# A change to a kernel

A Trainium2 kernel in raw Bass. Each change is traced through the code before it is run; then its result is given, and at the end why.

## The inputs

From the reference program:

~~~python
kernel_name = 'mk_early_fusion_d1_tok_img768_r4_2cabc1'
~~~

The reference program's inputs, by name, type and shape:

~~~text
x: float32 [8, 3, 96, 96]
txt: float32 [8, 512, 192]
L0_tok_W: float32 [192, 768]
L0_tok_b: float32 [192]
L0_attn_Wq: float32 [192, 192]
L0_attn_Wk: float32 [192, 192]
L0_attn_Wv: float32 [192, 192]
L0_attn_Wo: float32 [192, 192]
L0_attn_gammas: float32 [3]
L0_attn_gn_weight: float32 [192]
L0_attn_gn_bias: float32 [192]
L0_ffn_router_w: float32 [16, 192]
L0_ffn_w1: float32 [192, 3072]
L0_ffn_w2: float32 [3072, 192]
~~~

## The kernel

This version passes the check below. Parts that the changes do not touch are left out, as marked.

~~~python
import math
from contextlib import ExitStack
import concourse.bass as bass
from concourse import mybir
F32 = mybir.dt.float32
F32R = mybir.dt.float32r
ALU = mybir.AluOpType
ACT = mybir.ActivationFunctionType
AX = mybir.AxisListType
P = 128
B = 8
D = 192
IMG = 36
TXT = 512
L = IMG + TXT
NT = -(-L // P)
LAST = L - (NT - 1) * P
HALF = L // 2
H = 3
HD = D // H
KT = 6
EPS = 1e-5
NEG = -3.0e38
SUMS = 64
KEY_LAST = SUMS + NT - 1
LX = (NT - 1) * P + KEY_LAST
WIDTH = [LX - I * P for I in range(NT)]
OFF = [sum(WIDTH[:I]) for I in range(NT)]
PW = sum(WIDTH)
E = 16
EW = [128] * 8 + [256] * 8
TILE_E = [e for e in range(E) for _ in range(EW[e] // P)]
NW = len(TILE_E)
LAST_OF = [max(k for k in range(NW) if TILE_E[k] == e) for e in range(E)]
TOPK = 8
W1_SHARE = NW * P // B
W2_PART = 3
W2_PARTS = NW // W2_PART
TOKENS = B * L
TW = 512
WIDTHS = [512] * 2 + [480] * 7
NTT = len(WIDTHS)
FROM = [sum(WIDTHS[:t]) for t in range(NTT)]
SEG = 4
U_BANK = 3
QK_W, V_W, O_W, R_W = 512, D, D, E
AW = QK_W + V_W + O_W + R_W
DECAY_L = 127 + L + 1
def rows(I):
    return P if I < NT - 1 else LAST
def width(t):
    return WIDTHS[t]
def down_banks(t):
    return 4 if t % 2 else 6
def up_bank(j):
    return j % 2 if j < NW else j % 3
X_BANKS = (6, 1)
QK_BANKS = (4, 6, 1, 3)
SCORE_BANKS = [(2, 4), (0, 5), (2, 6)]
V_BANKS = ((4, NT - 1, 1), (0, 0, 2), (1, 2, 2))
PT_BANKS = [(1, 3, 2, 6), (1, 3, 0, 4), (0, 7, 5, 6)]
O_BANKS = (5, 3, 7)
WO_BANKS = (5, 4, 0)
GN_BANK = 0
TILE_ORDER = (0, 1, 4, 2, 3)
LAST_PT1 = (1, 3, 0, 6)
LAST_PT2 = (4, 5, 4, 5)
LAST_WO = {5: (2, 7, 6), 6: (4, 5, 2), 7: (4, 5, 2)}
LAST_GN = {6: 5, 7: 3}
LAST_O = 2
ATTEND_TILES = ((0, 3, 4), (1, 2))
ATTEND_W = (2 * P + LAST, 2 * P)
ATTEND_AT = {0: 0, 3: P, 4: 2 * P, 1: ATTEND_W[0], 2: ATTEND_W[0] + P}
PT_AT = {4: 0, 2: L, 3: L + 3 * P, 1: L + 7 * P, 0: L + 9 * P}
def score_at(hh, I):
    two_banks, third = SCORE_BANKS[hh]
    if I in (2, 3):
        return 512 * third + (I - 2) * (L - 2 * P)
    return 512 * two_banks + {0: 0, 1: L, 4: L + L - P}[I]
def nth(b, per, k):
    return b * per + k
def early_fusion(nc, patches, txt, tok_w, tok_b, gammas, gn_w, gn_b, attn_w, w1, w2, out):
    ctx = ExitStack()
    staging = ExitStack()
    def sb(name, shape, dt=F32, scope=ctx):
        return scope.enter_context(nc.sbuf_tensor(name, shape, dt))
    def sem(name):
        return ctx.enter_context(nc.semaphore(name))
    with ctx:
# ... lines 90 to 108 left out
        ps = ctx.enter_context(nc.psum_tensor("ps", [P, 8, 512], F32))
        psf = ps[:, :, :].rearrange("p b n -> p (b n)")
        def sg(name, shape, dt=F32):
            return sb(name, shape, dt, staging)
        aw_raw = sg("aw_raw", [P, 2, AW])
# ... lines 114 to 132 left out
        decay, xn, xa_hi, xa_lo, xb, q01_hi, q01_lo, k01_hi, k01_lo, q2, k2_hi, k2_lo, sc0, sc1, pr1 = both[0]
# ... lines 134 to 173 left out
        decay_rows = nc.dram_tensor("decay_rows", [H, P * DECAY_L], F32).ap()
        comb_dram = nc.dram_tensor("comb_dram", [E, TOKENS], F32).ap()
        h_dram = nc.dram_tensor("h_dram", [TOKENS, D], F32).ap()
# ... lines 177 to 186 left out
        qk_done, qk_hi, qk_lo = sem("qk_done"), sem("qk_hi"), sem("qk_lo")
# ... lines 188 to 191 left out
        pt_done, pt_copied = sem("pt_done"), sem("pt_copied")
        o_done, o_copied = sem("o_done"), sem("o_copied")
# ... lines 194 to 210 left out
        def apart(eng, name):
            eng.sem_inc(tick[name], 1)
        def iterations(body):
            for b in range(B):
                body(b, tail=b > 0, later=b > 1, more=b < B - 1, ahead=b < B - 2)
        LB = B - 1
        STEPS = NTT * NW
        def tokens(ap, b, I):
            return ap[:rows(I), bass.ds(b, 1), I, :].rearrange("p a d -> p (a d)")
        @block.sync
        def _(sp):
            def load_h(b0, b1, s):
                src = txt[b0:b1]
                sp.dma_start(h[IMG:P, b0:b1, 0, :], src[:, 0:P - IMG, :].rearrange("b p d -> p b d")).then_inc(s, 16)
                for I in range(1, NT - 1):
                    lo = I * P - IMG
                    sp.dma_start(h[:, b0:b1, I, :], src[:, lo:lo + P, :].rearrange("b p d -> p b d")).then_inc(s, 16)
                sp.dma_start(h[0:LAST, b0:b1, NT - 1, :], src[:, TXT - LAST:TXT, :].rearrange("b p d -> p b d")).then_inc(s, 16)
            sp.dma_start(gam[:, :], gammas.partition_broadcast(P)).then_inc(ld_gam, 16)
            for i in range(2):
                part = slice(i * KT // 2, (i + 1) * KT // 2)
                sp.dma_start(pat[:, part, :], patches[:, part, :]).then_inc(ld_pat[i], 16)
                sp.dma_start(tokw[:, part, :], tok_w[:, part, :]).then_inc(ld_pat[i], 16)
            sp.dma_start(tokb[:, :], tok_b).then_inc(ld_pat[1], 16)
            load_h(0, 1, ld_h0)
# ... lines 236 to 245 left out
            def store_ct(t):
                n = width(t)
                sp.wait_ge(ct_copied, t + 1)
                sp.dma_start(comb_dram[:, FROM[t]:FROM[t] + n], ct[:, 0:n]).then_inc(ct_stored, 16)
            def store_h(u):
                sp.wait_ge(wo_added, nth(u, 3, 3))
                dst = h_dram[bass.ds(u * L, L), :]
                src = h[:, bass.ds(u, 1), :, :].rearrange("p a t d -> p (a t) d")
                sp.dma_start(dst[0:(NT - 1) * P, :].rearrange("(t p) d -> p t d", p=P), src[:, 0:NT - 1, :]).then_inc(h_stored, 16)
                sp.dma_start(dst[(NT - 1) * P:L, :], src[0:LAST, NT - 1, :]).then_inc(h_stored, 16)
            def by_segment(ap, t):
                return ap[FROM[t]:FROM[t] + width(t), :].rearrange("(g p) d -> p g d", g=SEG)
            def load_res(t):
                if t >= 3:
                    sp.wait_ge(out_stored[t % 3], 16 * (t // 3))
                r = width(t) // SEG
                sp.dma_start(res[t % 3][:r, :, :], by_segment(h_dram, t)).then_inc(ld_res[t % 3], 16)
            def load_w2(p):
                if p >= 2:
                    sp.wait_ge(w2_split, p - 1)
                sp.dma_start(w2_raw[p % 2], w2[:, p * W2_PART:(p + 1) * W2_PART, :]).then_inc(ld_w2[p % 2], 16)
            def body(b, tail, later, more, ahead):
                if not more:
                    sp.wait_ge(h_stored, 32 * (B - 3))
                    for t in range(3):
                        load_res(t)
                sp.wait_ge(w1_split, nth(b, 1, 1))
                if more:
                    sp.dma_start(w1_raw, w1[:, :, bass.ds((b + 1) * W1_SHARE, W1_SHARE)]).then_inc(ld_w1, 16)
                else:
                    load_w2(0)
                    load_w2(1)
                if later and more:
                    store_h(b - 2)
            iterations(body)
            def gates(t, first, end):
                n = width(t)
                for e in range(first, end):
                    last = LAST_OF[(e - 4) % E] + 1
                    if e >= 4:
                        sp.wait_ge(gated, nth(t, NW, last))
                    elif t:
                        sp.wait_ge(gated, nth(t - 1, NW, last))
                    src = comb_dram[e, FROM[t]:FROM[t] + n].partition_broadcast(P)
                    sp.dma_start(gate[e % 4][:, 0:n], src).then_inc(ld_gate[e % 4], 16)
            def store_out(t):
                sp.wait_ge(out_ready, t + 1)
                r = width(t) // SEG
                sp.dma_start(by_segment(out_rows, t), res[t % 3][:r, :, :]).then_inc(out_stored[t % 3], 16)
# ... lines 295 to 330 left out
        def _(pool):
# ... lines 332 to 351 left out
            def rstd_of(b, var_sem, rs, m2, ve, nmean, ready, n=NT):
                pool.wait_ge(var_sem, nth(b, 1, 1))
                pool.tensor_tensor(rs[:, :], ve[:, :], neg_half[:, 0:n], ALU.pow)
                pool.tensor_tensor(nmean[:, :], zeros[:, 0:n], m2[:, :, 0], ALU.subtract)
                pool.drain()
                pool.tensor_tensor(nmean[:, :], nmean[:, :], rs[:, :], ALU.mult).then_inc(ready, 1)
            def twice(normed, n, dst, ready):
                pool.wait_ge(normed, n)
                apart(pool, "pool")
                pool.tensor_copy(dst[:, :, D:256], dst[:, :, P:D]).then_inc(ready, 1)
            def norm_next(b):
                pool.drain()
                pool.wait_ge(xt_done, nth(b - 1, 2, 2))
                apart(pool, "pool")
                for I in range(NT):
                    r = rows(I)
                    pool.tensor_scalar(xn[:r, I, 0:D], tokens(h, b, I), rstd[:r, I:I + 1], nmr[:r, I:I + 1], ALU.mult, ALU.add)
                pool.drain()
                pool.tensor_copy(xn[:, :, D:256], xn[:, :, P:D]).then_inc(xn_ready, 1)
            def norm_second():
                r = width(1) // SEG
                pool.wait_ge(ld_res[1], 16)
                apart(pool, "pool")
                for g in range(SEG):
                    pool.tensor_scalar(xn2[:r, g, 0:D], res[1][:r, g, :], rstdb[:r, g:g + 1], nmrb[:r, g:g + 1], ALU.mult, ALU.add)
                pool.drain()
                pool.tensor_copy(xn2[:, :, D:256], xn2[:, :, P:D]).then_inc(xn2_ready, 1)
# ... lines 379 to 406 left out
            def y_values(t):
# ... lines 408 to 417 left out
                for i, (p0, lo, hi) in enumerate(((0, y01_lo, y01_hi), (HD, y2, y2))):
                    if i:
                        pool.drain()
                    pool.tensor_tensor(lo[p0:P, :], o[p0:P, i, :], hi[p0:P, :], ALU.subtract).then_inc(y_lo, 1)
                pool.drain()
            def second_rstd(t):
                rstd_of(t, ln2_var, rstdb, mvb, vepsb, nmrb, ln2_rstd, SEG)
            def second_twice(t):
                twice(ln2_normed, t + 1 if t == 0 else t, xn2, xn2_ready)
            def split_w2(p):
# ... lines 428 to 435 left out
                pool.tensor_tensor(w2_r[:, part, HD:P], raw[:, :, P + HD:256], w2_r[:, part, HD:P],
                                   ALU.subtract).then_inc(w2_split, 1)
            def body(b, tail, later, more, ahead):
                if not more:
                    second_rstd(0)
                    second_twice(0)
                if b == 0:
                    rstd_of(1, ln1_var, rstd, mv, veps, nmr, ln1_rstd)
                if more:
                    norm_next(b + 1)
                if ahead:
                    pool.drain()
                    rstd_of(b + 2, ln1_var, rstd, mv, veps, nmr, ln1_rstd)
                halve_w1(b)
                if tail and more:
                    gn_coefficients(b - 1)
                    y_values(b - 1)
                if not more:
                    second_rstd(1)
                    pool.drain()
                    pool.wait_ge(x2t_done, 2)
                    norm_second()
# ... lines 458 to 468 left out
        def _(sc_eng):
            a = sc_eng
            def copy(dst, src):
                return a.activation(dst, src, ACT.Copy)
            a.wait_ge(ld_aw, 16)
            copy(aw_hi[:, :, :], aw_raw[:, :, :]).then_inc(aw_hi_ready, 1)
            a.wait_ge(emb_done, 1)
            a.activation(emb[:, 0, :], ps[:, 0, 0:B * IMG], ACT.Identity, bias=tokb[:, 0:1])
            a.activation(emb[0:HD, 1, :], ps[0:HD, 1, 0:B * IMG], ACT.Identity, bias=tokb[0:HD, 1:2]).then_inc(emb_copied, 1)
            def round_router():
                a.wait_ge(aw_lo_ready, 1)
                for i, w in enumerate((aw_hi, aw_lo)):
                    last = copy(rw[:, :, i, :], w[:, :, QK_W + V_W + O_W:AW])
                last.then_inc(rw_ready, 1)
            def second_norm(t, segs=range(SEG)):
                r = width(t) // SEG
                if 0 in segs:
                    a.wait_ge(ln2_rstd, t + 1)
                for g in segs:
                    last = a.activation(xn2[:r, g, 0:D], res[t % 3][:r, g, :], ACT.Identity, bias=nmrb[:r, g:g + 1],
                                        scale=rstdb[:r, g:g + 1])
                if SEG - 1 in segs:
                    last.then_inc(ln2_normed, 1)
            def norm_apply(b, rs, nmean, rs_ready, dst, normed, tiles=range(NT)):
                a.wait_ge(rs_ready, nth(b, 1, 1))
                for I in tiles:
                    r = rows(I)
                    last = a.activation(dst[:r, I, 0:D], tokens(h, b, I), ACT.Identity, bias=nmean[:r, I:I + 1],
                                        scale=rs[:r, I:I + 1])
                last.then_inc(normed, 1)
            def x_hi(b, c):
                a.wait_ge(xt_ext, nth(b, 2, c + 1))
                at = 512 * X_BANKS[c]
                copy((xa_hi, xb)[c][:, :], psf[:, at:at + LX]).then_inc(xt_hi, 1)
            def halves(bank):
                return ps[:, bank:bank + 2, 0:HALF]
            def two(ap):
                return ap.rearrange("p (a n) -> p a n", a=2)
            def scale_probs(b):
                a.wait_ge(den_ready, nth(b, 1, 1))
                for I in range(2):
                    t = pr[0][:, OFF[I]:OFF[I] + WIDTH[I]]
                    last = a.activation(t, t, ACT.Copy, scale=inv_den[0][:, I:I + 1])
                last.then_inc(probs_scaled, 1)
            def qk_round(b, tiles):
                for i, (dst, bank) in enumerate(zip((q01_hi, q2, k01_hi, k2_hi), QK_BANKS)):
                    if i not in tiles:
                        continue
                    a.wait_ge(qk_done, nth(b, 4, i + 1))
                    copy(two(dst[:, :]), halves(bank)).then_inc(qk_hi, 1)
            def v_copy(b, parts):
                for i, (bank, t0, n) in enumerate(V_BANKS):
                    if i not in parts:
                        continue
                    r = P if n == 2 else KEY_LAST
                    a.wait_ge(v_done, nth(b, 3, i + 1))
                    src = ps[:r, bank, 0:256 * n].rearrange("p (t d) -> p t d", t=n)
                    copy(v[:r, t0:t0 + n, :], src[:, :, 0:D]).then_inc(v_copied, 1)
            def exps(b, hh, tiles=range(NT)):
                s = hh % 2
                if hh == 0 and not (isinstance(b, int) and b == 0):
                    a.wait_ge(pt_done, nth(b - 1, 4 * H, 4 * H))
                for I in tiles:
                    if I == 0:
                        a.wait_ge(nm_ready, nth(b, 2 * H, 2 * hh + 1))
                    elif I == 1:
                        a.wait_ge(nm_ready, nth(b, 2 * H, 2 * hh + 2))
                        a.activation(zero_score[s][:, :], nm[s][:, :], ACT.Exp)
                    r = rows(I)
                    cols = slice(OFF[I], OFF[I] + WIDTH[I])
                    last = a.activation(pr[s][:r, cols], sc[s][:r, cols], ACT.Exp, bias=nm[s][:r, I:I + 1],
                                        accum_out=row_sum[s][:r, I:I + 1])
                    if I == NT - 1:
                        last.then_inc(exp_done, 1)
            def pt_copy(b, hh, groups=(0, 1, 2, 3), banks=None):
                for g in groups:
                    bank = (banks or PT_BANKS[hh])[g]
                    a.wait_ge(pt_done, nth(b, 4 * H, 4 * hh + g + 1))
                    if g == 0:
                        dst = two(pt[:KEY_LAST, 0:2 * ATTEND_W[0]])[:, :, 0:2 * P]
                        last = copy(dst, two(ps[:KEY_LAST, bank, :]))
                    elif g == 1:
                        copy(pt[:KEY_LAST, 2 * P:2 * P + LAST], ps[:KEY_LAST, bank, 0:LAST])
                        last = copy(pt[:, PT_AT[2]:PT_AT[2] + 3 * P], ps[:, bank, P:4 * P])
                    elif g == 2:
                        last = copy(pt[:, PT_AT[3]:PT_AT[3] + 4 * P], ps[:, bank, :])
                    else:
                        last = copy(pt[:, PT_AT[1]:PT_AT[1] + 3 * P], ps[:, bank, 0:3 * P])
                    last.then_inc(pt_copied, 1)
            def o_copy(b, hh, bank):
                a.wait_ge(o_done, nth(b, 3, hh + 1))
# ... lines 560 to 562 left out
                for half, n in enumerate(ATTEND_W):
                    for p in ((0,), (HD,), (0, HD))[hh]:
                        last = copy(ot[b % 2][p:p + HD, hh // 2, at:at + n], ps[HD * half:HD * half + HD, bank, 0:n])
                    at += n
                last.then_inc(o_copied, 1)
            def y_of(dst, t, i):
                return a.activation(dst, ot[t % 2][:, i, :], ACT.Identity, bias=gshift[:, i:i + 1], scale=gscale[:, i:i + 1])
            def y_round(t, i):
                if i == 0:
                    a.wait_ge(y_coeff, nth(t, 1, 1))
                    a.wait_ge(wo_done, nth(t - 1, 3, 3))
                y_of((y01_hi, y2)[i][:, :], t, i)
            def y_whole(t, i):
                y_of(ot[t % 2][:, i, :], t, i).then_inc(y_hi, 1)
            def x2_round(t, c, bank=U_BANK):
                n = width(t)
                a.wait_ge(x2t_done, nth(t, 2, c + 1))
                copy(x2[t % 2][:, 2 * c, 0:n], ps[:, bank, 0:n]).then_inc(x2_hi, 1)
            def logits_exp(t):
                r = width(t) // SEG
                a.wait_ge(l_sub, t + 1)
                a.activation(lexp[:r, :, :], lsub[:r, :, :], ACT.Exp).then_inc(l_exp, 1)
            def comb_copy(t, bank=U_BANK):
                n = width(t)
                a.wait_ge(ct_done, t + 1)
                if t:
                    a.wait_ge(ct_stored, 16 * t)
                copy(ct[:, 0:n], ps[0:E, bank, 0:n]).then_inc(ct_copied, 1)
            def body(b, tail, later, more, ahead):
                t = b - 1
                qk_round(b, (0, 1))
                if tail:
                    scale_probs(t)
                qk_round(b, (2, 3))
                if tail:
                    pt_copy(t, 2)
                if not more:
                    second_norm(0)
                exps(b, 0)
                v_copy(b, (0,))
                exps(b, 1, (0,))
                v_copy(b, (1,))
                exps(b, 1, (1,))
                v_copy(b, (2,))
                if not more:
                    x2_round(0, 0, 5)
                    x2_round(0, 1, 4)
                exps(b, 1, (2, 3, 4))
                pt_copy(b, 0)
                if tail:
                    o_copy(t, 2, O_BANKS[2])
                exps(b, 2, (0,))
                if not more:
                    logits_exp(0)
                pt_copy(b, 1, banks=None if more else LAST_PT1)
                o_copy(b, 0, O_BANKS[0])
                if more:
                    x_hi(b + 1, 0)
                    x_hi(b + 1, 1)
                else:
                    comb_copy(0, 4)
                exps(b, 2, (1, 2, 3, 4))
                o_copy(b, 1, O_BANKS[1])
# ... lines 626 to 630 left out
            def gelu(j):
                n = width(j // NW)
                a.wait_ge(up_done, j + 1)
                if j >= 3:
                    a.wait_ge(act_lo_ready, j - 2)
                a.activation(act[j % 3][:, 0:n], ps[:, up_bank(j), 0:n], ACT.Gelu_apprx_tanh).then_inc(gelu_done, 1)
            def act_round(j):
                n = width(j // NW)
                a.wait_ge(gated, j + 1)
                if j >= 3:
                    a.wait_ge(down_done, j - 2)
                copy(act_hi[j % 3][:, 0:n], act[j % 3][:, 0:n]).then_inc(act_hi_ready, 1)
            def acc_copy(t):
                n = width(t)
                a.wait_ge(down_done, nth(t, NW, NW))
                if t:
                    a.wait_ge(outt_done, t)
                else:
                    a.wait_ge(y_lo, nth(LB, 2, 2))
                copy(out_a[:, 0:n], ps[:, down_banks(t), 0:n]).then_inc(acc_a_copied, 1)
            def beside_first(k):
                if k == 0:
# ... lines 653 to 706 left out
        def _(dve):
# ... lines 708 to 714 left out
            while n < L - 1:
                m = min(n, L - 1 - n)
                dve.drain()
                for hh in range(H):
                    last = dve.tensor_scalar(drow[:, hh, 128 + n:128 + n + m], drow[:, hh, 128:128 + m],
                                             drow[:, hh, 127 + n:128 + n], None, ALU.mult)
                n += m
            last.then_inc(decay_built, 1)
            dve.memset(mv[:, :, :], 1.0)
            dve.memset(xn[:, NT - 1, :], 0.0)
            dve.wait_ge(aw_hi_ready, 1)
            dve.tensor_tensor(aw_lo[:, :, :], aw_raw[:, :, :], aw_hi[:, :, :], ALU.subtract).then_inc(aw_lo_ready, 1)
            def norm_stats(b, s6, m2, ve, signal):
                norm_parts(b, s6)
                dve.drain()
                norm_join(s6, m2, ve, signal)
            def norm_parts(b, s6, tiles=range(NT)):
                for I in tiles:
                    dve.bn_stats(s6[:rows(I), I, :], tokens(h, b, I))
            def norm_join(s6, m2, ve, signal):
                for I in range(NT):
                    dve.bn_aggr(m2[:rows(I), I, :], s6[:rows(I), I, :])
                dve.drain()
                dve.tensor_scalar(ve[:, :], m2[:, :, 1], EPS, None, ALU.add).then_inc(signal, 1)
            def norm_share(b, rs, nmean, rs_ready, dst, normed):
                dve.wait_ge(rs_ready, nth(b, 1, 1))
                for I in range(NT):
                    r = rows(I)
                    for at, f0 in ((0, 0), (D, P)):
                        if at or I < DVE_TILES:
                            last = dve.tensor_scalar(dst[:r, I, at:at + D - f0], tokens(h, b, I)[:, f0:D],
                                                     rs[:r, I:I + 1], nmean[:r, I:I + 1], ALU.mult, ALU.add)
                last.then_inc(normed, 1)
            def image_tokens(i):
                return dve.tensor_copy(h[0:IMG, 2 * i:2 * i + 2, 0, :],
                                       ps[0:IMG, 2 + i, 0:2 * D].rearrange("p (b d) -> p b d", b=2))
# ... lines 751 to 762 left out
            for t in (0, 1):
                dve.memset(mx[t][:, :], 0.0)
                dve.memset(row_sum[t][:, :], 1.0)
            dve.memset(mvb[:, :, :], 1.0)
            dve.memset(vepsb[:, :], 1.0)
            for I in range(NT):
                dve.memset(lower_count[:, I:I + 1], float((P - 1) * I))
            def sub(dst, src, hi):
                return dve.tensor_tensor(dst, src, hi, ALU.subtract)
            def halves(bank, p0=0):
                return ps[p0:P, bank:bank + 2, 0:HALF]
            def two(ap):
                return ap.rearrange("p (a n) -> p a n", a=2)
            def x_ext(b):
                for i, bank in enumerate(X_BANKS):
                    dve.wait_ge(xt_done, nth(b, 2, i + 1))
                    dve.tensor_reduce(ps[:, bank + 1, SUMS:KEY_LAST],
                                      ps[:, bank, :].rearrange("p (t n) -> p t n", n=P), AX.X, ALU.add).then_inc(xt_ext, 1)
            def x_lo(b, chunks=(0, 1)):
                for c in chunks:
                    dve.wait_ge(xt_hi, nth(b, 2, c + 1))
                    at = 512 * X_BANKS[c]
                    if c == 0:
                        sub(xa_lo[:, :], psf[:, at:at + LX], xa_hi[:, :]).then_inc(xt_lo, 1)
                    else:
                        sub(xb[HD:P, :], psf[HD:P, at:at + LX], xb[HD:P, :]).then_inc(xt_lo, 1)
            def qk_rest(b, tiles):
                for i, (dst, hi) in enumerate(((q01_lo, q01_hi), (q2, q2), (k01_lo, k01_hi), (k2_lo, k2_hi))):
                    bank = QK_BANKS[i]
                    if i not in tiles:
                        continue
                    p0 = HD if dst is q2 else 0
                    dve.wait_ge(qk_hi, nth(b, 4, i + 1))
                    sub(two(dst[p0:P, :]), halves(bank, p0), two(hi[p0:P, :])).then_inc(qk_lo, 1)
            def apply_decay(b, hh):
                s = hh % 2
                for I in TILE_ORDER:
                    r, n = rows(I), L - P * I
                    if hh != 1 and I in (0, 2):
                        dve.wait_ge(s_done, nth(b, 4, hh + 1 + I // 2))
                        apart(dve, "dve")
                    at = score_at(hh, I)
                    dve.tensor_tensor_reduce(out=sc[s][:r, OFF[I]:OFF[I] + n], in0=psf[:r, at:at + n],
                                             in1=decay[:r, hh, 0:n], scale=1.0 / 8, scalar=0.0 if I else NEG,
                                             op0=ALU.mult, op1=ALU.max,
                                             accum_out=mx[s][:r, I:I + 1]).then_inc(decayed, 1)
                    if I in (0, 3):
                        dve.drain()
                        cols = slice(0, 1) if I == 0 else slice(1, NT)
                        dve.tensor_scalar(nm[s][:, cols], mx[s][:, cols], -1.0, None, ALU.mult).then_inc(nm_ready, 1)
# ... lines 813 to 827 left out
            def gn_stats(t, i):
                dve.wait_ge(o_copied, nth(t, 3, i + 2))
                for j in range(2):
                    dve.bn_stats(gst[:, i, 6 * j:6 * j + 6], ot[t % 2][:, i, j * HALF:(j + 1) * HALF])
            def gn_partial(t):
                gn_stats(t, 1)
                dve.drain()
                for i in range(2):
                    dve.bn_aggr(gmv[:, i, :], gst[:, i, :])
                dve.drain()
                dve.tensor_tensor(gtmp[:, :], gmv[:, :, 0], gmv[:, :, 0], ALU.mult)
                dve.drain()
                dve.tensor_tensor(gmv[:, :, 1], gmv[:, :, 1], gtmp[:, :], ALU.add).then_inc(gn_part, 1)
# ... lines 841 to 851 left out
            def y_rest(t, parts=(0, 1)):
                for i in parts:
                    p0, lo, hi = ((0, y01_lo, y01_hi), (HD, y2, y2))[i]
                    dve.wait_ge(y_hi, nth(t, 2, i + 1))
                    sub(lo[p0:P, :], ot[t % 2][p0:P, i, :], hi[p0:P, :]).then_inc(y_lo, 1)
            def add_attention(t, banks, parts=(0, 1, 2)):
                for i in parts:
                    bank, t0, n = banks[i], 2 * i, (2, 2, 1)[i]
                    r = P if n == 2 else LAST
                    dve.wait_ge(wo_done, nth(t, 3, i + 1))
                    dst = h[:r, bass.ds(t, 1), t0:t0 + n, :].rearrange("p a t d -> p (a t) d")
                    src = ps[:r, bank, 0:256 * n].rearrange("p (t d) -> p t d", t=n)[:, :, 0:D]
                    dve.tensor_tensor(dst, src, dst, ALU.add).then_inc(wo_added, 1)
                dve.drain()
            def second_norm(t):
                r = width(t) // SEG
                dve.wait_ge(ld_res[t % 3], 16 * (t // 3 + 1))
                if t == 1:
                    dve.wait_ge(ln2_normed, 1)
                elif t == 2:
                    dve.wait_ge(xn2_ready, 2)
                elif t:
                    dve.wait_ge(ln2_normed, t - 1)
                for g in range(SEG):
                    dve.bn_stats(st6b[:r, g, :], res[t % 3][:r, g, :])
                dve.drain()
                for g in range(SEG):
                    dve.bn_aggr(mvb[:r, g, :], st6b[:r, g, :])
                dve.drain()
                dve.tensor_scalar(vepsb[:r, :], mvb[:r, :, 1], EPS, None, ALU.add).then_inc(ln2_var, 1)
            def x2_rest(t, c, bank=U_BANK):
                n, dst = width(t), x2[t % 2]
                dve.wait_ge(x2_hi, nth(t, 2, c + 1))
                if c == 0:
                    sub(dst[:, 1, 0:n], ps[:, bank, 0:n], dst[:, 0, 0:n]).then_inc(x2_lo, 1)
                else:
                    sub(dst[HD:P, 2, 0:n], ps[HD:P, bank, 0:n], dst[HD:P, 2, 0:n]).then_inc(x2_lo, 1)
            def wide(ap, n):
                return ap.unsqueeze(2).broadcast_to([ap.shape[0], SEG, n])
            def router_shift(t, bank=U_BANK):
                r = width(t) // SEG
                dve.wait_ge(lg_done, t + 1)
                parts = ps[:r, bank, 0:SEG * 2 * E].rearrange("p (g i e) -> p g e i", g=SEG, i=2)
                dve.tensor_reduce(lsum[:r, :, :], parts, AX.X, ALU.add)
                dve.drain()
                dve.tensor_reduce(lmax[:r, :], lsum[:r, :, :], AX.X, ALU.max)
                dve.drain()
                dve.tensor_tensor(lsub[:r, :, :], lsum[:r, :, :], wide(lmax[:r, :], E), ALU.subtract).then_inc(l_sub, 1)
            def router_top(t):
                r = width(t) // SEG
                dve.wait_ge(l_exp, t + 1)
                apart(dve, "dve")
                for g in range(SEG):
                    dve.max(top[:r, g, :], lexp[:r, g, :])
            def router_left(t):
                r = width(t) // SEG
                dve.drain()
                for g in range(SEG):
                    dve.match_replace(left[:r, g, :], top[:r, g, :], lexp[:r, g, :], -1.0)
                dve.tensor_reduce(tsum[:r, :], top[:r, :, :], AX.X, ALU.add)
            def router_weights(t):
                r = width(t) // SEG
                dve.drain()
                dve.reciprocal(tinv[:r, :], tsum[:r, :])
                dve.tensor_scalar(left[:r, :, :], left[:r, :, :], 0.0, None, ALU.is_lt)
                dve.drain()
                dve.tensor_tensor(chosen[:r, :, :], left[:r, :, :], lexp[:r, :, :], ALU.mult)
                dve.drain()
                dve.tensor_tensor(comb[:r, :, :], chosen[:r, :, :], wide(tinv[:r, :], E), ALU.mult).then_inc(comb_ready, 1)
            def body(b, tail, later, more, ahead):
                t = b - 1
                if isinstance(b, int) and b == 0:
                    dve.wait_ge(ld_h, 16 * NT)
                qk_rest(b, (0, 1, 2, 3))
                if tail:
                    gn_stats(t, 0)
                if tail and ahead:
                    dve.wait_ge(ln1_rstd, nth(b, 1, 2))
                    norm_stats(b + 2, st6, mv, veps, ln1_var)
                if not more:
                    second_norm(0)
                if b == 0:
                    dve.wait_ge(ld_decay, 16)
                    dve.wait_ge(consts, 3)
                apply_decay(b, 0)
                apply_decay(b, 1)
                if not tail:
                    norm_stats(1, st6, mv, veps, ln1_var)
                normalise(b, 0)
                apply_decay(b, 2)
                if later and more:
                    add_attention(b - 2, WO_BANKS, (0,))
                if not more:
                    x2_rest(0, 0, 5)
                    x2_rest(0, 1, 4)
                normalise(b, 1)
                if later and more:
                    add_attention(b - 2, WO_BANKS, (1, 2))
                if not tail:
                    dve.wait_ge(ln1_rstd, 2)
                    norm_stats(2, st6, mv, veps, ln1_var)
                if not more:
                    router_shift(0, 4)
                if tail:
                    gn_partial(t)
                if more:
                    x_ext(b + 1)
                    x_lo(b + 1)
                else:
                    second_norm(1)
                    router_top(0)
                    router_left(0)
                    router_weights(0)
                if tail:
                    gn_variance(t, GN_BANK if more else LAST_GN[t])
                normalise(b, 2)
                if not more:
                    add_attention(b - 2, LAST_WO[b - 2])
# ... lines 970 to 972 left out
            def weigh(j):
                t, e = j // NW, TILE_E[j % NW]
                n = width(t)
                dve.wait_ge(gelu_done, j + 1)
                dve.wait_ge(ld_gate[e % 4], 16 * (t * (E // 4) + e // 4 + 1))
                dve.tensor_tensor(act[j % 3][:, 0:n], act[j % 3][:, 0:n], gate[e % 4][:, 0:n], ALU.mult).then_inc(gated, 1)
            def act_rest(j):
                n = width(j // NW)
                dve.wait_ge(act_hi_ready, j + 1)
                sub(act_lo[j % 3][:, 0:n], act[j % 3][:, 0:n], act_hi[j % 3][:, 0:n]).then_inc(act_lo_ready, 1)
            def acc_copy(t):
                n = width(t)
                dve.wait_ge(down_done, nth(t, NW, NW))
                if t:
                    dve.wait_ge(outt_done, t)
                dve.tensor_copy(out_r[:, 0:n], ps[:, down_banks(t) + 1, 0:n]).then_inc(acc_r_copied, 1)
            def add_out(t):
# ... lines 990 to 996 left out
                dve.drain()
                dve.tensor_tensor(hb[:r, :, P:D], rest[:, :, 0:HD], out_t[:r, :, :], ALU.add).then_inc(out_ready, 1)
            def beside_first(k):
                if k == 2:
# ... lines 1001 to 1059 left out
        def _(pe):
            def mm(dst, w, x, start, stop):
                return pe.matmul(dst, w, x, start=start, stop=stop)
            def series(dst, pairs):
                for i, (w, x) in enumerate(pairs):
                    last = mm(dst, w, x, i == 0, i == len(pairs) - 1)
                return last
# ... lines 1067 to 1082 left out
            def weights(c0, c1):
                return aw_hi[:, 0, c0:c1], aw_lo[:, 0, c0:c1], aw_hi[:, 1, c0:c1], aw_lo[:, 1, c0:c1]
            def x_transpose(b):
                if isinstance(b, int) and b == 0:
                    pe.wait_ge(first_normed, 2)
                else:
                    pe.wait_ge(xn_ready, nth(b - 1, 1, 1))
                    if b >= 2:
                        pe.wait_ge(o_copied, nth(b - 2, 3, 3))
                for c in range(2):
                    if c == 1 and b:
                        pe.wait_ge(pt_copied, nth(b - 1, 4 * H, 4 + 1))
                    for I in range(NT):
                        bank, at = (X_BANKS[c], I * P) if I < NT - 1 else (X_BANKS[c] + 1, 0)
                        last = pe.transpose(ps[:, bank, at:at + P], xn[:, I, c * P:(c + 1) * P], ident[:, :])
                    last.then_inc(xt_done, 1)
            def qk(b, tail):
                for i in range(4):
                    tile, bank = (0, 2, 1, 3)[i], QK_BANKS[i]
                    if i == 0 and tail:
                        pe.wait_ge(o_copied, nth(b - 1, 3, 1))
                    if i == 3:
                        if tail:
                            pe.wait_ge(o_copied, nth(b - 1, 3, 2))
                        pe.wait_ge(qk_lo, nth(b, 4, 1))
                    ah, al, bh, bl = weights(tile * P, (tile + 1) * P)
                    passes = ((ah, xa_hi, xt_hi, 1), (al, xa_hi, None, 0), (ah, xa_lo, xt_lo, 1), (bh, xb, xt_lo, 2), (bl, xb, None, 0))
                    for p, (w, x, written, k) in enumerate(passes):
                        if i == 0 and written:
                            pe.wait_ge(written, nth(b, 2, k))
                        for n in range(2):
                            last = mm(ps[:, bank + n, 0:HALF], w, x[:, n * HALF:(n + 1) * HALF], p == 0, p == len(passes) - 1)
                    last.then_inc(qk_done, 1)
            def values(b):
                ah, al, bh, bl = weights(QK_W, QK_W + V_W)
                for bank, t0, n in V_BANKS:
                    pe.wait_ge(decayed, nth(b, NT * H, NT + 3 if n == 2 else NT))
                    for i in range(n):
                        I = t0 + i
# ... lines 1122 to 1124 left out
                                      [(xa_hi[:, c], ah), (xa_hi[:, c], al), (xa_lo[:, c], ah), (xb[:, c], bh), (xb[:, c], bl)])
                    last.then_inc(v_done, 1)
            def score_parts(hh, I):
                at = score_at(hh, I)
                cuts = (0, 512, L) if I == 0 else (I * P, L)
                return [(psf[:rows(I), at + m0 - I * P:at + m1 - I * P], m0, m1) for m0, m1 in zip(cuts, cuts[1:])]
            def scores_pair(b, tail):
                pe.wait_ge(qk_lo, nth(b, 4, 4))
                if tail:
                    pe.wait_ge(pt_copied, nth(b - 1, 4 * H, 2 * 4 + 1))
                passes = ((q01_hi, k01_hi), (q01_hi, k01_lo), (q01_lo, k01_hi))
                for I in TILE_ORDER:
                    if I == 2 and tail:
                        pe.wait_ge(pt_copied, nth(b - 1, 4 * H, 2 * 4 + 3))
                    q = slice(I * P, I * P + rows(I))
                    for both in zip(score_parts(0, I), score_parts(1, I)):
                        for i, (a_, b_) in enumerate(passes):
                            for hh, (dst, m0, m1) in enumerate(both):
                                g = slice(HD * hh, HD * hh + HD)
                                last = mm(dst, a_[g, q], b_[g, m0:m1], i == 0, i == len(passes) - 1)
                    if I in (4, 3):
                        last.then_inc(s_done, 1)
            def scores_third(b):
                pe.wait_ge(decayed, nth(b, NT * H, 3))
                for I in TILE_ORDER:
                    q = slice(I * P, I * P + rows(I))
                    for dst, m0, m1 in score_parts(2, I):
                        last = series(dst, [(q2[:, q], k[:, m0:m1]) for k in (k2_hi, k2_lo)])
                    if I in (4, 3):
                        last.then_inc(s_done, 1)
            def gn_sums(t, bank=GN_BANK):
                pe.wait_ge(gn_part, nth(t, 1, 1))
                mm(ps[:, bank, GN_AT:GN_AT + 4], head_mean[:, :], gmv[:, :, :].rearrange("p i k -> p (i k)"), True, True).then_inc(gn_sum, 1)
            def project(t, banks):
# ... lines 1159 to 1171 left out
            def probs_transpose(b, hh, groups=(0, 1, 2, 3), banks=None):
                s = hh % 2
                def tile(bank, at, I, J):
                    n, src = (P if J < NT - 1 else KEY_LAST), OFF[I] + (J - I) * P
                    return pe.transpose(ps[:n, bank, at:at + P], pr[s][:, src:src + n], ident[:, :])
                for g in groups:
                    bank = (banks or PT_BANKS[hh])[g]
                    if g == 0:
                        pe.wait_ge(probs_ready, nth(b, H, hh + 1))
                        if hh == 2:
                            pe.wait_ge(probs_scaled, nth(b, 1, 1))
                        for i, I in enumerate((0, 3, 1, 2)):
                            last = tile(bank, i * P, I, NT - 1)
                    elif g == 1:
                        tile(bank, 0, NT - 1, NT - 1)
                        for I in range(3):
                            last = tile(bank, (I + 1) * P, I, 2)
                    elif g == 2:
                        for i, I in enumerate((0, 3, 1, 2)):
                            last = tile(bank, i * P, I, 3)
                    else:
                        for I in range(2):
                            tile(bank, I * P, I, 1)
                        last = tile(bank, 2 * P, 0, 0)
                    last.then_inc(pt_done, 1)
            def attend(b, hh, bank):
                c = slice(hh * HD, hh * HD + HD)
                for J, copied in ((4, 2), (2, 2), (3, 3), (1, 4), (0, 4)):
                    pe.wait_ge(pt_copied, nth(b, 4 * H, 4 * hh + copied))
                    k, at = (KEY_LAST if J == NT - 1 else P), PT_AT[J]
                    for half, tiles in enumerate(ATTEND_TILES):
# ... lines 1203 to 1233 left out
            def comb_transpose(t, bank=U_BANK):
                r = width(t) // SEG
                pe.wait_ge(comb_ready, t + 1)
                for g in range(SEG):
                    last = pe.transpose(ps[0:E, bank, g * r:(g + 1) * r], comb[:r, g, :], ident[:r, :r])
                last.then_inc(ct_done, 1)
            def body(b, tail, later, more, ahead):
                t = b - 1
                qk(b, tail)
                if tail:
                    if t:
                        pe.wait_ge(gn_var, nth(t - 1, 1, 1))
                    probs_transpose(t, 2, (0,))
                    pe.wait_ge(qk_lo, nth(b, 4, 2))
                    probs_transpose(t, 2, (1, 2, 3))
                scores_pair(b, tail)
                if tail:
                    attend(t, 2, O_BANKS[2])
                scores_third(b)
                values(b)
                pe.wait_ge(decayed, nth(b, NT * H, 2 * NT))
                if not more:
                    x2_transpose(0, 0, 5)
                    pe.wait_ge(v_copied, nth(b, 3, 1))
                    x2_transpose(0, 1, 4)
                elif later:
                    pe.wait_ge(v_copied, nth(b, 3, 2))
                    project(b - 2, WO_BANKS)
                pe.wait_ge(v_copied, nth(b, 3, 3))
                probs_transpose(b, 0, (0,))
                pe.wait_ge(decayed, nth(b, NT * H, 2 * NT + 3))
                probs_transpose(b, 0, (1, 2))
                pe.wait_ge(decayed, nth(b, NT * H, 3 * NT))
                probs_transpose(b, 0, (3,))
                if not more:
                    logits(0, 4)
                elif later:
                    pe.wait_ge(wo_added, nth(b - 2, 3, 1))
                attend(b, 0, O_BANKS[0])
                probs_transpose(b, 1, (0, 1))
                if later and more:
                    pe.wait_ge(wo_added, nth(b - 2, 3, 3))
                probs_transpose(b, 1, (2, 3), None if more else LAST_PT1)
                if more:
                    x_transpose(b + 1)
                attend(b, 1, O_BANKS[1])
                if not more:
                    comb_transpose(0, 4)
                    pe.wait_ge(o_copied, nth(b, 3, 1))
                if tail:
                    gn_sums(t, GN_BANK if more else LAST_GN[t])
                if not more:
                    project(b - 2, LAST_WO[b - 2])
# ... lines 1287 to 1306 left out
            def down(j):
# ... lines 1308 to 1323 left out
                mm(ps[:, bank + 1, 0:n], w2_r[:, k, :], hi, first, False)
                mm(ps[:, bank + 1, 0:n], w2_r[:, k, :], lo, False, last_k).then_inc(down_done, 1)
            def out_transpose(t):
                r, bank = width(t) // SEG, down_banks(t)
                pe.wait_ge(acc_a_copied, t + 1)
                pe.wait_ge(acc_r_copied, t + 1)
                for g in range(SEG):
                    pe.transpose(ps[:r, bank, g * P:(g + 1) * P], out_a[:, g * r:(g + 1) * r], ident[:, :])
                    last = pe.transpose(ps[:r, bank + 1, g * P:(g + 1) * P], out_r[:, g * r:(g + 1) * r], ident[:, :])
                last.then_inc(outt_done, 1)
            def beside_first(k):
# ... lines 1335 to 1338 left out
                elif k == 1:
                    pe.wait_ge(pt_copied, nth(LB, 4 * H, 2 * 4 + 2))
                    probs_transpose(LB, 2, (2, 3), LAST_PT2)
                elif k == 2:
                    attend(LB, 2, LAST_O)
                elif k == 5:
                    pe.wait_ge(o_copied, nth(LB, 3, 3))
                    gn_sums(LB, LAST_GN[LB])
                elif k == 6:
# ... lines 1348 to 1388 left out
DVE_TILES = 2
GN_AT = 256
def _stack(np, wt):
    return np.ascontiguousarray(np.stack([wt[0:128], np.concatenate([wt[128:192], wt[128:192]])], axis=1))
def kernel(x, txt, L0_tok_W, L0_tok_b, L0_attn_Wq, L0_attn_Wk, L0_attn_Wv, L0_attn_Wo, L0_attn_gammas,
           L0_attn_gn_weight, L0_attn_gn_bias, L0_ffn_router_w, L0_ffn_w1, L0_ffn_w2):
    import concourse.bacc as bacc
    import numpy as np
    from concourse.bass_utils import run_bass_kernel_spmd
    f = lambda t: np.asarray(t)
    img = f(x).reshape(B, 3, 6, 16, 6, 16).transpose(1, 3, 5, 0, 2, 4).reshape(KT, P, B * IMG)
    wq, wk, wv, wo, wr = f(L0_attn_Wq).T, f(L0_attn_Wk).T, f(L0_attn_Wv).T, f(L0_attn_Wo).T, f(L0_ffn_router_w).T
    q2, k2 = wq[:, 128:], wk[:, 128:]
    attn = np.concatenate([wq[:, 0:128], wk[:, 0:128], q2, q2, k2, k2, wv, wo, wr], axis=1)
    w2 = f(L0_ffn_w2).reshape(NW, P, D).transpose(1, 0, 2)
    def columns(vec):
        return np.stack([vec[0:128], np.concatenate([vec[128:192], vec[128:192]])], axis=1)
    arrays = {
        "patches": img.transpose(1, 0, 2),
        "txt": f(txt),
        "tok_w": f(L0_tok_W).T.reshape(KT, P, D).transpose(1, 0, 2),
        "tok_b": columns(f(L0_tok_b)),
        "gammas": f(L0_attn_gammas),
# ... lines 1412 to 1419 left out
    args = [nc.dram_tensor(n, a.shape, F32, kind="ExternalInput").ap() for n, a in arrays.items()]
    out = nc.dram_tensor("out", (B, L, D), F32, kind="ExternalOutput").ap()
# ... lines 1422 to 1425 left out
~~~

## The check

Each version is built for the chip and then run in the instruction-level simulator with its race detector on. The run must end, and the outputs must be finite and agree with the reference within bounds. A version can fail by a data race, a semaphore race, a deadlock, NaN or inf, wrong values, a read of memory that it has not written, or a refusal by the build. The simulator fills memory that was never written with NaN and refuses most reads of bytes that still belong to an earlier tile.

## Change 1, to the kernel above

~~~diff
--- before.py
+++ after.py
@@ -43,7 +43,7 @@
 FROM = [sum(WIDTHS[:t]) for t in range(NTT)]
 SEG = 4
 U_BANK = 3
-QK_W, V_W, O_W, R_W = 512, D, D, E
+QK_W, V_W, O_W, R_W = 3 * P, D, D, E
 AW = QK_W + V_W + O_W + R_W
 DECAY_L = 127 + L + 1
 def rows(I):
@@ -55,10 +55,10 @@
 def up_bank(j):
     return j % 2 if j < NW else j % 3
 X_BANKS = (6, 1)
-QK_BANKS = (4, 6, 1, 3)
+QK_BANKS = (4, 6, 1)
 SCORE_BANKS = [(2, 4), (0, 5), (2, 6)]
 V_BANKS = ((4, NT - 1, 1), (0, 0, 2), (1, 2, 2))
-PT_BANKS = [(1, 3, 2, 6), (1, 3, 0, 4), (0, 7, 5, 6)]
+PT_BANKS = [(1, 3, 2, 6), (1, 3, 0, 4), (0, 3, 4, 5)]
 O_BANKS = (5, 3, 7)
 WO_BANKS = (5, 4, 0)
 GN_BANK = 0
@@ -500,8 +500,6 @@
                 a.wait_ge(xt_ext, nth(b, 2, c + 1))
                 at = 512 * X_BANKS[c]
                 copy((xa_hi, xb)[c][:, :], psf[:, at:at + LX]).then_inc(xt_hi, 1)
-            def halves(bank):
-                return ps[:, bank:bank + 2, 0:HALF]
             def two(ap):
                 return ap.rearrange("p (a n) -> p a n", a=2)
             def scale_probs(b):
@@ -510,12 +508,11 @@
                     t = pr[0][:, OFF[I]:OFF[I] + WIDTH[I]]
                     last = a.activation(t, t, ACT.Copy, scale=inv_den[0][:, I:I + 1])
                 last.then_inc(probs_scaled, 1)
-            def qk_round(b, tiles):
-                for i, (dst, bank) in enumerate(zip((q01_hi, q2, k01_hi, k2_hi), QK_BANKS)):
-                    if i not in tiles:
-                        continue
-                    a.wait_ge(qk_done, nth(b, 4, i + 1))
-                    copy(two(dst[:, :]), halves(bank)).then_inc(qk_hi, 1)
+            def qk_round(b, part):
+                dst, p0, i = ((q01_hi[:, :], 0, 0), (q2[0:HD, :], 0, 1), (k2_hi[HD:P, :], HD, 1), (k01_hi[:, :], 0, 2))[part]
+                a.wait_ge(qk_done, nth(b, 3, i + 1))
+                src = ps[p0:p0 + dst.shape[0], QK_BANKS[i]:QK_BANKS[i] + 2, 0:HALF]
+                copy(two(dst), src).then_inc(qk_hi, 1)
             def v_copy(b, parts):
                 for i, (bank, t0, n) in enumerate(V_BANKS):
                     if i not in parts:
@@ -590,12 +587,15 @@
                 copy(ct[:, 0:n], ps[0:E, bank, 0:n]).then_inc(ct_copied, 1)
             def body(b, tail, later, more, ahead):
                 t = b - 1
-                qk_round(b, (0, 1))
+                qk_round(b, 0)
+                qk_round(b, 1)
                 if tail:
                     scale_probs(t)
-                qk_round(b, (2, 3))
+                for part in (2, 3):
+                    qk_round(b, part)
                 if tail:
                     pt_copy(t, 2)
+                copy(k2_hi[0:HD, :], k2_hi[HD:P, :]).then_inc(qk_hi, 1)
                 if not more:
                     second_norm(0)
                 exps(b, 0)
@@ -721,6 +721,7 @@
                 n += m
             last.then_inc(decay_built, 1)
             dve.memset(mv[:, :, :], 1.0)
+            dve.memset(k2_lo[HD:P, :].bitcast(F32), 0.0)
             dve.memset(xn[:, NT - 1, :], 0.0)
             dve.wait_ge(aw_hi_ready, 1)
             dve.tensor_tensor(aw_lo[:, :, :], aw_raw[:, :, :], aw_hi[:, :, :], ALU.subtract).then_inc(aw_lo_ready, 1)
@@ -769,8 +770,6 @@
                 dve.memset(lower_count[:, I:I + 1], float((P - 1) * I))
             def sub(dst, src, hi):
                 return dve.tensor_tensor(dst, src, hi, ALU.subtract)
-            def halves(bank, p0=0):
-                return ps[p0:P, bank:bank + 2, 0:HALF]
             def two(ap):
                 return ap.rearrange("p (a n) -> p a n", a=2)
             def x_ext(b):
@@ -786,14 +785,12 @@
                         sub(xa_lo[:, :], psf[:, at:at + LX], xa_hi[:, :]).then_inc(xt_lo, 1)
                     else:
                         sub(xb[HD:P, :], psf[HD:P, at:at + LX], xb[HD:P, :]).then_inc(xt_lo, 1)
-            def qk_rest(b, tiles):
-                for i, (dst, hi) in enumerate(((q01_lo, q01_hi), (q2, q2), (k01_lo, k01_hi), (k2_lo, k2_hi))):
-                    bank = QK_BANKS[i]
-                    if i not in tiles:
-                        continue
-                    p0 = HD if dst is q2 else 0
-                    dve.wait_ge(qk_hi, nth(b, 4, i + 1))
-                    sub(two(dst[p0:P, :]), halves(bank, p0), two(hi[p0:P, :])).then_inc(qk_lo, 1)
+            def qk_rest(b):
+                for lo, hi, p0, i, made in ((q01_lo[:, :], q01_hi[:, :], 0, 0, 1), (q2[HD:P, :], q2[0:HD, :], 0, 1, 2),
+                                            (k2_lo[0:HD, :], k2_hi[HD:P, :], HD, 1, 3), (k01_lo[:, :], k01_hi[:, :], 0, 2, 4)):
+                    dve.wait_ge(qk_hi, nth(b, 5, made))
+                    src = ps[p0:p0 + lo.shape[0], QK_BANKS[i]:QK_BANKS[i] + 2, 0:HALF]
+                    sub(two(lo), src, two(hi)).then_inc(qk_lo, 1)
             def apply_decay(b, hh):
                 s = hh % 2
                 for I in TILE_ORDER:
@@ -922,7 +919,7 @@
                 t = b - 1
                 if isinstance(b, int) and b == 0:
                     dve.wait_ge(ld_h, 16 * NT)
-                qk_rest(b, (0, 1, 2, 3))
+                qk_rest(b)
                 if tail:
                     gn_stats(t, 0)
                 if tail and ahead:
@@ -1097,14 +1094,10 @@
                         last = pe.transpose(ps[:, bank, at:at + P], xn[:, I, c * P:(c + 1) * P], ident[:, :])
                     last.then_inc(xt_done, 1)
             def qk(b, tail):
-                for i in range(4):
-                    tile, bank = (0, 2, 1, 3)[i], QK_BANKS[i]
+                for i in range(3):
+                    tile, bank = (0, 2, 1)[i], QK_BANKS[i]
                     if i == 0 and tail:
                         pe.wait_ge(o_copied, nth(b - 1, 3, 1))
-                    if i == 3:
-                        if tail:
-                            pe.wait_ge(o_copied, nth(b - 1, 3, 2))
-                        pe.wait_ge(qk_lo, nth(b, 4, 1))
                     ah, al, bh, bl = weights(tile * P, (tile + 1) * P)
                     passes = ((ah, xa_hi, xt_hi, 1), (al, xa_hi, None, 0), (ah, xa_lo, xt_lo, 1), (bh, xb, xt_lo, 2), (bl, xb, None, 0))
                     for p, (w, x, written, k) in enumerate(passes):
@@ -1131,11 +1124,11 @@
             def scores_pair(b, tail):
                 pe.wait_ge(qk_lo, nth(b, 4, 4))
                 if tail:
-                    pe.wait_ge(pt_copied, nth(b - 1, 4 * H, 2 * 4 + 1))
+                    pe.wait_ge(pt_copied, nth(b - 1, 4 * H, 2 * 4 + 2))
                 passes = ((q01_hi, k01_hi), (q01_hi, k01_lo), (q01_lo, k01_hi))
                 for I in TILE_ORDER:
                     if I == 2 and tail:
-                        pe.wait_ge(pt_copied, nth(b - 1, 4 * H, 2 * 4 + 3))
+                        pe.wait_ge(pt_copied, nth(b - 1, 4 * H, 3 * 4))
                     q = slice(I * P, I * P + rows(I))
                     for both in zip(score_parts(0, I), score_parts(1, I)):
                         for i, (a_, b_) in enumerate(passes):
@@ -1146,6 +1139,7 @@
                         last.then_inc(s_done, 1)
             def scores_third(b):
                 pe.wait_ge(decayed, nth(b, NT * H, 3))
+                pe.wait_ge(qk_hi, nth(b, 5, 5))
                 for I in TILE_ORDER:
                     q = slice(I * P, I * P + rows(I))
                     for dst, m0, m1 in score_parts(2, I):
@@ -1244,7 +1238,8 @@
                     if t:
                         pe.wait_ge(gn_var, nth(t - 1, 1, 1))
                     probs_transpose(t, 2, (0,))
-                    pe.wait_ge(qk_lo, nth(b, 4, 2))
+                    pe.wait_ge(o_copied, nth(t, 3, 2))
+                    pe.wait_ge(qk_lo, nth(b, 4, 1))
                     probs_transpose(t, 2, (1, 2, 3))
                 scores_pair(b, tail)
                 if tail:
@@ -1399,7 +1394,7 @@
     img = f(x).reshape(B, 3, 6, 16, 6, 16).transpose(1, 3, 5, 0, 2, 4).reshape(KT, P, B * IMG)
     wq, wk, wv, wo, wr = f(L0_attn_Wq).T, f(L0_attn_Wk).T, f(L0_attn_Wv).T, f(L0_attn_Wo).T, f(L0_ffn_router_w).T
     q2, k2 = wq[:, 128:], wk[:, 128:]
-    attn = np.concatenate([wq[:, 0:128], wk[:, 0:128], q2, q2, k2, k2, wv, wo, wr], axis=1)
+    attn = np.concatenate([wq[:, 0:128], wk[:, 0:128], q2, k2, wv, wo, wr], axis=1)
     w2 = f(L0_ffn_w2).reshape(NW, P, D).transpose(1, 0, 2)
     def columns(vec):
         return np.stack([vec[0:128], np.concatenate([vec[128:192], vec[128:192]])], axis=1)
~~~

### Trace

1. The hunks in order.
- `QK_W` 512 → 384.
- `QK_BANKS` loses bank pair 3/4. `PT_BANKS[2]` becomes (0, 3, 4, 5).
- ScalarE: `halves` goes, and `qk_round` takes a part: q01_hi; q2[0:64]; k2_hi[64:128]; k01_hi.
- ScalarE body: a fifth `qk_hi` increment comes from `copy(k2_hi[0:HD, :], k2_hi[HD:P, :])`.
- VectorE: a memset of k2_lo[64:128]; `qk_rest` is rewritten with `qk_hi` at five per batch.
- TensorE: `qk` has three tiles, and waits move in `qk`, `scores_pair`, `scores_third` and `body`.
- Host: `attn` concatenates one q2 and one k2.

2. Do the weight columns agree? The array is 128+128+64+64+192+192+16 = 784 columns, and AW = 384+192+192+16 = 784. Tiles (0, 2, 1) read columns 0:128, 256:384 and 128:256. Tile 2 therefore yields q2 on PSUM partitions 0..63 and k2 on 64..127, which are the partitions `qk_round` and `qk_rest` read. V starts at 384, as `weights(QK_W, ...)` expects. These indices agree.

3. Semaphore counts. `qk_done` gets 3 per batch and is waited at 3b+1, 3b+2, 3b+2, 3b+3. `qk_hi` gets 5 per batch, all from ScalarE. VectorE waits 5b+1 to 5b+4, and TensorE waits 5b+5. `qk_lo` still gets 4. For b=0 the last values are 3, 5, 4; for b=3 they are 12, 20, 16; for b=7 they are 24, 40, 32. Each semaphore has one incrementing engine, so no count is ambiguous.

4. Third-head arithmetic. q2 holds hi in rows 0..63 and lo in 64..127. k2_hi holds hi in both halves. k2_lo holds lo in 0..63 and zeros in 64..127. The two matmuls give q_hi·k_hi + q_lo·k_hi and q_hi·k_lo. Only q_lo·k_lo has gone, a second-order term that the pair heads also omit. The values stay close.

5. New operand partitions. VectorE subtracts q2[0:64] from PSUM 0..63 into q2[64:128], and k2_hi[64:128] from PSUM 64..127 into k2_lo[0:64]. Each has a single PSUM input and one SBUF input, so the rule on two SBUF inputs in different quadrants is not engaged. Output on other partitions than the input occurs in `o_copy` too: `ot[...][p:p+HD, ...]` from `ps[HD * half:...]`. Legal on the printed evidence.

6. Who owns k2_lo[64:128] after the prologue memset? No printed line writes that half again. k2_lo belongs to `both[0]`; the overlay lines are left out, so aliasing with staging cannot be traced. xn, from the same group, is also memset there. Later `qk_lo` increments from VectorE, with several drains between, order the memset before the TensorE read.

7. Banks of `qk`. i=0 uses 4, 5, guarded by `o_copied` 3(b-1)+1 for bank 5 and by the earlier `attend` waits on `pt_copied` for bank 4. i=1 uses 6, 7 and i=2 uses 1, 2; both held x, whose readers finish by `xt_lo` 2b+2, waited during i=0. Nothing writes bank 3 here any more, so the removed i=3 waits guarded a write that no longer exists.

8. Third-head transposes in a middle trip, b=3, t=2. Group 0 in bank 0 keeps the `gn_var` wait. Group 1 in bank 3 follows `o_copied` ≥ 8, the copy out of `O_BANKS[1]`. Groups 2 and 3 in banks 4 and 5 follow `qk_lo` ≥ 13, VectorE's read of q01, which itself waited for ScalarE's read at `qk_hi` ≥ 16. All are ordered.

9. `scores_pair`, b=3. Tiles 0, 1, 4 reach 548+420+36 = 1004 columns, so they fill banks 2/3 and 0/1. Banks 0 and 3 need copies of groups 0 and 1: `pt_copied` ≥ 24+10 = 34. Banks 1/2 need `qk_lo` ≥ 16. Tiles 2, 3 use banks 4 and 5 and wait for `pt_copied` ≥ 36, all four groups. Bank 7 for `attend(t, 2)` is free by `qk_lo` ≥ 16, and bank 6 for the third head likewise. The last trip, b=7, uses the same banks; `LAST_PT2` serves a later stage.

10. Can the new waits form a cycle? TensorE finishes `qk` before asking for `qk_lo` 4b+1. ScalarE supplies parts 0 and 1, then awaits `den_ready` of the previous batch, whose normalisation VectorE already passed. ScalarE's `pt_copy(t, 2)` needs transposes that TensorE issues before `scores_third`, the only waiter for the fifth `qk_hi`. No cycle appears.

11. The fifth copy reads k2_hi[64:128], written by the same ScalarE queue in part 2. Which wait covers that write's completion? For b=0 the order is part 2 copy (`qk_hi` 3), `a.wait_ge(qk_done, 3)`, part 3 copy (`qk_hi` 4), then the copy that reads k2_hi. It has no wait of its own. `qk_done` 3 comes from TensorE, which never awaits `qk_hi` in `qk`. No ScalarE drain stands there.

12. Does the tail path cover it? For b=3 `pt_copy(2, 2)` awaits `pt_done`, whose TensorE side awaited `qk_lo` ≥ 13. That reaches only `qk_hi` ≥ 16, part 0; part 2 is 18. `scale_probs` comes before part 2. So no semaphore chain covers part 2 in any batch.

13. Is queue order enough? The Trainium skill, in the VectorE page on DRAIN, says that the drain does not make a same-engine read-after-write safe, measured also for a ScalarE accumulator output feeding the next op, and that a semaphore or one intervening VectorE op removed the stale read. Here one ScalarE copy intervenes, so silicon may well be right, but a detector wants an edge. Elsewhere the code supplies one: `act_round` awaits `gated`, `scale_probs` awaits `den_ready`, and VectorE and GpSimd chains place `drain()`. The new copy is the printed dependent ScalarE pair without such an edge.

14. Write-after-read on k2_hi in the next batch: ScalarE awaits `qk_done` of b+1, issued after `scores_third(b)` on TensorE, whose matmuls complete in order. This closes.

15. Forecast. Counts, banks and columns hold. The fault met first is the unsynchronised read of k2_hi[64:128] in batch 0, present on every schedule if same-queue order is not taken as completion. The residual doubts are whether the detector accepts ScalarE queue order, and the unseen overlay under k2_lo. A data race is the likelier result.

Verdict before the run: it fails with a data race (chance of passing: 36 in 100).

### Result

The version failed with a data race.

~~~text
RaceCondition: Single-core race (core 0)
READ(k2_hi) without proper synchronization with prior op WRITE(k2_hi) which is Activation instruction #13, but this READ is only synchronized with Activation instructions through #8.
Prior Instruction I-976 : ACT Activation wait:S[qk_done]>=2 out=[dt.float32r@k2_hi_set+35072:[[548, 64], [1, 548]]] in=[dt.float32@ps_set+265216:[[4096, 64], [512, 2], [1, 274]], 0, 1, 0] func=ActivationFunctionType.Copy  update:S[qk_hi]++1
Current Instruction I-979 : ACT Activation out=[dt.float32r@k2_hi_set:[[548, 64], [1, 548]]] in=[dt.float32r@k2_hi_set+35072:[[548, 64], [1, 548]], 0, 1, 0] func=ActivationFunctionType.Copy  update:S[qk_hi]++1
~~~

## Trying a fix

Step 11 found it: I-976 is its part 2 write of k2_hi[64:128], ScalarE instruction #13, and I-979 its fifth copy, synchronized only through #8. The copy needs a completion wait; ScalarE's own `qk_hi` at 5b+4 covers parts 2 and 3.

~~~diff
--- before.py
+++ after.py
@@ -596,4 +596,5 @@
                 if tail:
                     pt_copy(t, 2)
+                a.wait_ge(qk_hi, nth(b, 5, 4))
                 copy(k2_hi[0:HD, :], k2_hi[HD:P, :]).then_inc(qk_hi, 1)
                 if not more:
~~~

Before the fifth copy ScalarE has issued exactly 5b+4 increments of `qk_hi`, all attached to its own copies, so the wait can be met and orders the read after part 2. No count changes, and the fifth increment now follows the counted ones. Left as risks are the memset of k2_lo[64:128], whose overlay is not printed, and the moved bank waits, which the first race may have hidden. A pass is the likelier outcome. Chance of passing: 77 in 100.

The patched version passed the check.

The run confirms that the wait on `qk_hi` ends the race and that no fault hid behind it in the simulator; the patched version was not run on a chip. The patch cures the fault with slightly more order than needed: the part 2 write is complete at 5b+3, while 5b+4 also holds the fifth copy until part 3 has finished. The rest of the change stays. The printed lines show no other place to mend.

## Why change 1 failed

The deciding rule comes from the message: issue order on one engine does not synchronise a read with an earlier write. Harm on a chip is unclear, because at least one copy stands between, and the intervening operation that the Trainium skill's VectorE page reports as enough was a VectorE one. The former code had no such read: `copy(two(dst[:, :]), halves(bank))` filled all 128 partitions from PSUM.

The trace in hindsight. The forecast was right, and by the real cause. Steps 11 and 12 decided it, and both hold. The result settles the doubt in steps 13 and 15: the detector does not take ScalarE queue order as completion, even with one copy between. The patched version also removes the worry about left-out overlay lines in step 6 as far as the simulator goes. Step 10 leaned on the left-out `normalise` for `den_ready`; the pass shows that no simulated deadlock arises.

To carry over. When a change makes an engine read a buffer that the same engine wrote earlier, find the semaphore wait or drain that covers that write's completion; a neighbouring copy's wait counts only if its chain reaches the write.
